# A change to a kernel

A Trainium2 kernel in raw Bass. Each change is traced through the code before it is run; then its result is given, and at the end why.

## The inputs

From the reference program:

~~~python
kernel_name = 'mk_conv_preact_d4_conv_nhwc128_3249d6'
~~~

The reference program's inputs, by name, type and shape:

~~~text
x: float32 [4, 128, 128, 128]
L0_conv_A_kernel: float32 [128, 7, 7]
L0_conv_B_kernel: float32 [128, 7, 7]
L0_conv_gate_A_kernel: float32 [128, 7, 7]
L0_conv_gate_B_kernel: float32 [128, 7, 7]
L0_conv_W_out: float32 [128, 128]
L0_conv_b_out: float32 [128]
L1_conv_Wa1: float32 [128, 16]
L1_conv_ba1: float32 [16]
L1_conv_Wa2: float32 [128, 16]
L1_conv_ba2: float32 [16]
L1_conv_Wb1: float32 [128, 16]
L1_conv_bb1: float32 [16]
L1_conv_Wb2: float32 [128, 16]
L1_conv_bb2: float32 [16]
L1_conv_ln2_g: float32 [16]
L1_conv_ln2_b: float32 [16]
L1_conv_Wg: float32 [128, 128]
L1_conv_bg: float32 [128]
L1_conv_Wz: float32 [16, 128]
L1_conv_bz: float32 [128]
L2_conv_Wix: float32 [128, 128]
L2_conv_Wim: float32 [128, 128]
L2_conv_Wfx: float32 [128, 128]
L2_conv_Wfm: float32 [128, 128]
L2_conv_Wcx: float32 [128, 128]
L2_conv_Wcm: float32 [128, 128]
L2_conv_Wox: float32 [128, 128]
L2_conv_Wom: float32 [128, 128]
L2_conv_bi: float32 [1, 128]
L2_conv_bf: float32 [1, 128]
L2_conv_bc: float32 [1, 128]
L2_conv_bo: float32 [1, 128]
L3_conv_W: float32 [9, 128, 128]
~~~

## The kernel

This version passes the check below. Parts that the changes do not touch are left out, as marked.

~~~python
# ... lines 1 to 6 stand in the diff
ACT = mybir.ActivationFunctionType
AX = mybir.AxisListType
B, H, W, C = 4, 128, 128, 128
P = 128
PLANE = H * W
TILE = 512
ROWS = TILE // W
TILES = PLANE // TILE
GROUP = 4
GN_EPS = 1e-5
SA = 64.0
SW = 64.0
DESCALE = 1.0 / (SA * SW)
class Names:
    def __init__(self, nc, stage):
        self.nc, self.stage, self.stack, self.sems = nc, stage, ExitStack(), []
        self.stack.callback(self.clear)
    def sb(self, name, shape, dt=F32):
        return self.stack.enter_context(self.nc.sbuf_tensor(f"{self.stage}_{name}", shape, dt))
    def ps(self, name, shape, dt=F32):
        return self.stack.enter_context(self.nc.psum_tensor(f"{self.stage}_{name}", shape, dt))
    def sem(self, name):
        self.sems.append(self.nc.alloc_semaphore(f"{self.stage}_{name}"))
        return self.sems[-1]
    def clear(self):
        if self.sems:
            self.nc.clear_and_free_semaphores(self.sems)
            self.nc.all_engine_barrier()
def group_matrix(nc, pool, zeros_done, g):
    nc.gpsimd.memset(g[:, :], 1.0 / GROUP).then_inc(zeros_done, 1)
    pool.wait_ge(zeros_done, 1)
    v = g[:, :].rearrange("c (q r) -> c q r", r=GROUP)
    nc.gpsimd.affine_select(out=v, in_=v, compare_op=ALU.is_ge, fill=0.0, base=0,
                            pattern=[[-GROUP, P // GROUP], [0, GROUP]], channel_multiplier=1).then_inc(zeros_done, 1)
    pool.wait_ge(zeros_done, 2)
    nc.gpsimd.affine_select(out=v, in_=v, compare_op=ALU.is_ge, fill=0.0, base=GROUP - 1,
                            pattern=[[GROUP, P // GROUP], [0, GROUP]], channel_multiplier=-1).then_inc(zeros_done, 1)
def group_norm_coefficients(nc, n, stats, coef, gain, first_loads):
    own = Names(nc, n.stage)
    with own.stack:
        st = own.sb("gn_st", [C, B, TILES * 6])
        mv = own.sb("gn_mv", [C, B, 2])
        mom = own.sb("gn_mom", [C, 2, B])
        mg = own.sb("gn_mg", [C, 2, B])
        t = own.sb("gn_t", [C, 6, B])
        g = own.sb("gn_group", [C, C])
        pm = own.ps("gn_pm", [C, 512])
        loaded, group_ready, moments, averaged, var_ready, root_ready, step = (
            n.sem(f"gn_{x}") for x in ("loaded", "group_ready", "moments", "averaged", "var_ready", "root_ready", "step"))
        with nc.Block() as block:
            @block.sync
            def _(sp):
                sp.dma_start(st[:, :, :], stats).then_inc(loaded, 16)
                first_loads(sp)
            @block.gpsimd
            def _(pool):
                group_matrix(nc, pool, group_ready, g)
            @block.tensor
            def _(pe):
                pe.wait_ge(group_ready, 3)
                pe.wait_ge(moments, 1)
                nc.tensor.matmul(pm[:, 0:2 * B], g[:, :], mom[:, :, :].rearrange("c a b -> c (a b)"),
                                 start=True, stop=True).then_inc(averaged, 1)
            @block.scalar
            def _(act):
                act.wait_ge(var_ready, 1)
                nc.scalar.activation(t[:, 2, :], t[:, 1, :], ACT.Sqrt).then_inc(root_ready, 1)
            @block.vector
            def _(dve):
                done = [0]
                def link(ins):
                    done[0] += 1
                    ins.then_inc(step, 1)
                    dve.wait_ge(step, done[0])
                dve.wait_ge(loaded, 16)
                for b in range(B):
                    last = nc.vector.bn_aggr(mv[:, b, :], st[:, b, :])
                link(last)
                nc.vector.tensor_copy(mom[:, 0, :], mv[:, :, 0])
                link(nc.vector.tensor_tensor(t[:, 0, :], mv[:, :, 0], mv[:, :, 0], ALU.mult))
# ... lines 87 to 107 left out
KS = 7
R = KS // 2
# ... lines 110 to 112 left out
SIDE = 2 * KS - 1
def around(side):
    return [(H - side // 2, 0, side // 2), (0, side // 2, side // 2 + 1)]
def stage_origin(nc, raw, gsum, ka, coef0, hf):
    n = Names(nc, "org")
    with n.stack:
        a32 = n.sb("a32", [C, KS, KS])
        co = n.sb("co", [C, B, 2])
        v = n.sb("v", [C, 6, B, KS, KS])
        sp_ = n.sb("sp", [C, 2, B, KS, KS])
        (in_w, in_h, done, sig_go, sig_done, ready, stored) = (
            n.sem(s) for s in ("in_w", "in_h", "done", "sig_go", "sig_done", "ready", "stored"))
        hf_t = hf.rearrange("c (b h w) -> c b h w", b=B, h=H)
        near = around(KS)
        with nc.Block() as block:
# ... lines 128 to 153 left out
            def _(dve):
                count = [0]
                def link(ins):
                    count[0] += 1
                    ins.then_inc(done, 1)
                    dve.wait_ge(done, count[0])
# ... lines 160 to 167 left out
                dve.sem_inc(sig_go, 1)
# ... lines 169 to 172 left out
                dve.sem_inc(sig_go, 1)
# ... lines 174 to 186 left out
def stage_mix(nc, x, hf, w_out, b_out, x1, stats1):
# ... lines 188 to 191 left out
    with n.stack:
# ... lines 193 to 202 left out
        with own.stack:
            pb = own.ps("pb", [C, TILE])
# ... lines 205 to 234 left out
        acc = [n.ps(f"acc{k}", [C, TILE]) for k in range(4)]
# ... lines 236 to 241 left out
        with nc.Block() as block:
# ... lines 243 to 296 left out
            def _(dve):
                def rest(i, k):
                    for u in range(2):
                        cols = slice(u * TILE, (u + 1) * TILE)
                        dve.wait_ge(hi_done, i * 4 + (2 * k + u + 1))
                        nc.vector.scalar_tensor_tensor(hl[:, k, cols], hin[:, k, cols], SA, hh[:, k, cols],
# ... lines 303 to 318 left out
            def _(pe):
                def pair(i, k, first):
                    pe.wait_ge(x_in[k], i * 16 + 16)
                    for u in range(2):
                        cols = slice(u * TILE, (u + 1) * TILE)
# ... lines 324 to 329 left out
                        for a, b in ((wh, hh), (wh, hl), (wl, hh)):
                            last = nc.tensor.matmul(acc[2 * k + u][:, :], a[:, :], b[:, k, cols], start=False,
                                                    stop=(a is wl), skip_group_check=True)
# ... lines 333 to 343 left out
SUMS = 2 * KS
WP = W + 2 * R
def load_channels(eng, x, xg, x_in, cg, piece):
    b, half = divmod(piece, 2)
    cols = slice(half * (W // 2), (half + 1) * (W // 2))
    eng.dma_start(xg[:, bass.ds((cg % 2) * B + b, 1), cols, :].rearrange("h a w c -> h (a w) c"),
                  x.rearrange("b h w c -> h b w c")[:, b, cols, bass.ds(cg * CG, CG)]).then_inc(x_in[b], 16)
def stage_ahead(nc, x, kb, kg, kga, taps, xg, x_in, taps_stored, raw, gsum):
    n = Names(nc, "ahd")
    M = B * SIDE
    with n.stack:
        k32 = n.sb("k32", [C, 2, KS, KS])
        dbl = n.sb("dbl", [C, 2, 2, KS, 2 * PER], F16)
        rot = n.sb("rot", [C, PER, 2 * SUMS, PER], F16)
        xp = n.sb("xp", [M, SIDE, C])
        ident = n.sb("ident", [P, P])
        ga = n.sb("ga", [C, KS * KS])
        pat = n.sb("pat", [C, SIDE * B, SIDE])
        acc = n.sb("acc", [C, KS * B, KS])
        SPLIT = TILE // M
        pt = n.ps("pt", [C, 2 * TILE])
        k_in, cleared, hi_done, lo_done, rotated, in_x, in_w, ident_ready, turned, done = (
            n.sem(s) for s in ("k_in", "cleared", "hi_done", "lo_done", "rotated", "in_x", "in_w", "ident_ready",
                               "turned", "done"))
        with nc.Block() as block:
# ... lines 369 to 395 left out
                for k in range(SIDE):
                    at = k * M if k < SPLIT else TILE + (k - SPLIT) * M
                    last = nc.tensor.transpose(pt[:, at:at + M], xp[:, k, :], ident[0:M, 0:M])
                last.then_inc(turned, 1)
            @block.vector
            def _(dve):
                count = [0]
                def link(ins):
                    count[0] += 1
                    ins.then_inc(done, 1)
                    dve.wait_ge(done, count[0])
                nc.vector.memset(dbl[:, :, :, :, :], 0.0).then_inc(cleared, 1)
                dve.wait_ge(cleared, 1)
                dve.wait_ge(k_in, 32)
                for k in range(2):
                    src = k32[:, k, :, :].rearrange("c i j -> c j i")
                    last = nc.vector.tensor_scalar(dbl[:, 0, k, :, 0:KS], src, SW, None, ALU.mult)
                last.then_inc(hi_done, 1)
                dve.wait_ge(hi_done, 1)
                for k in range(2):
                    src = k32[:, k, :, :].rearrange("c i j -> c j i")
                    last = nc.vector.scalar_tensor_tensor(dbl[:, 1, k, :, 0:KS], src, SW, dbl[:, 0, k, :, 0:KS],
                                                          ALU.mult, ALU.subtract)
                last.then_inc(lo_done, 1)
                dve.wait_ge(lo_done, 1)
                d = dbl[:, :, :, :, :].rearrange("c a k j m -> c (a k j) m")
                nc.vector.tensor_copy(d[:, :, PER:2 * PER], d[:, :, 0:PER]).then_inc(lo_done, 1)
                dve.wait_ge(lo_done, 2)
                for p in range(PER):
                    s = (R - p) % PER
                    last = nc.vector.tensor_copy(rot[:, p, :, :], d[:, :, s:s + PER])
                last.then_inc(rotated, 1)
                dve.wait_ge(in_w, 16)
                nc.vector.reduce_sum(gsum[:, :], ga[:, :], AX.X)
                dve.wait_ge(turned, 1)
                pf = pat[:, :, :].rearrange("c m s -> c (m s)")
                nc.vector.tensor_copy(pf[:, 0:SPLIT * M], pt[:, 0:SPLIT * M])
                link(nc.vector.tensor_copy(pf[:, SPLIT * M:SIDE * M], pt[:, TILE:TILE + (SIDE - SPLIT) * M]))
                bufs = (raw, acc)
                for i in range(KS):
                    for j in range(KS):
                        k = i * KS + j
                        win = pat[:, (KS - 1 - j) * B:(SIDE - j) * B, KS - 1 - i:SIDE - i]
                        if k == 0:
                            link(nc.vector.tensor_scalar(bufs[0][:, :, :], win, ga[:, 0:1], None, ALU.mult))
                        else:
                            link(nc.vector.scalar_tensor_tensor(bufs[k % 2][:, :, :], win, ga[:, k:k + 1],
                                                                bufs[1 - k % 2][:, :, :], ALU.mult, ALU.add))
def stage_depthwise(nc, x, xg, x_in, taps, taps_stored, coef0, hf):
    n = Names(nc, "dw")
    with n.stack:
        xn = n.sb("xn", [H, GROUP, B, W])
        xh = n.sb("xh", [H, 2, GROUP, B, WP], F16)
        xl = n.sb("xl", [H, 2, GROUP, B, WP], F16)
        vt = n.sb("v", [H, 2, GROUP, 2 * SUMS, PER], F16)
        circ = n.sb("circ", [H, 2, 2 * SUMS, H], F16)
        mask = n.sb("mask", [H, H], F16)
        mk = n.sb("mk", [H, 3, H])
        ones = n.sb("ones", [H, H])
        e = n.sb("e", [H, 2, B * W])
        bt = n.sb("bt", [H, 2, B * W])
        ln = n.sb("ln", [H, 2, B * W])
        so = n.sb("so", [H, 2, B * W])
        NG = QG * B
        bs = n.sb("bs", [H, NG, 6])
        mom = n.sb("mom", [H, 2, NG])
        sq = n.sb("sq", [H, 3, NG])
        mg = n.sb("mg", [H, 2, NG])
        t = n.sb("t", [H, 6, NG])
        coef = n.sb("coef", [H, NG, 2])
        gate_ps = [n.ps(f"gate{k}", [H, B * W]) for k in range(2)]
        val_ps = [n.ps(f"val{k}", [H, B * W]) for k in range(2)]
        pm = n.ps("pm", [H, TILE])
        v_in = [n.sem(f"v_in{k}") for k in range(2)]
        stored = [n.sem(f"stored{k}") for k in range(2)]
        (mask_parts, mask_ready, xn_done, hi_done, lo_done, xh_wrapped, xl_wrapped, circ_ready, gate_done, val_done, e_ready,
         cap_done, sig_done, bt_done, abs_done, lge_done, exp_done, ln_done, so_ready, stats_step, moments, averaged,
         var_ready, root_ready, coef_ready, coef_stored) = (
            n.sem(s) for s in (
                "mask_parts", "mask_ready", "xn_done", "hi_done", "lo_done", "xh_wrapped", "xl_wrapped", "circ_ready", "gate_done",
# ... lines 476 to 481 stand in the diff
        with nc.Block() as block:
            @block.sync
            def _(sp):
                def load_x(cg, piece):
                    load_channels(sp, x, xg, x_in, cg, piece)
                def load_v(q, s):
                    src = taps[:, bass.ds(q * GROUP, GROUP), :].rearrange("p c n -> p (c n)")
                    sp.dma_start(vt[:, s, :, :, :].rearrange("p c n m -> p (c n m)"),
                                 src.partition_broadcast(H // PER)).then_inc(v_in[s], 16)
                def store_coef(cg):
                    sp.wait_ge(coef_ready, cg + 1)
                    sp.dma_start(coef0[bass.ds(cg, 1), :], coef[0:1, :, :].rearrange("p g s -> p (g s)")
                                 ).then_inc(coef_stored, 16)
                def body(cg, first=False, ahead=True, last=False):
                    for g in range(QG):
                        if not (last and g == QG - 1):
                            if not (first and g == 0):
                                sp.wait_ge(circ_ready, cg * CG + g * PERQ)
                            load_v(cg * QG + (g + 1), (g + 1) % 2)
                        if g == QG - 1 and ahead:
                            sp.wait_ge(xn_done, (cg + 1) * (QG * B))
                            sp.wait_ge(hi_done, (cg + 1) * (QG * B))
                        for r in range(PERQ):
                            c = cg * CG + (g * PERQ + r)
                            sp.wait_ge(so_ready, c + 1)
                            sp.dma_start(hf_t[:, bass.ds(c, 1), :, :].rearrange("h a b w -> h (a b) w"),
                                         so[:, r % 2, :].rearrange("h (b w) -> h b w", b=B)).then_inc(stored[r % 2], 16)
                            if g == QG - 1 and ahead:
                                load_x(cg + 2, r)
                            if g == 0 and not first and not last:
                                load_x(cg + 1, PERQ + r)
                        if g == QG - 1 and not last:
                            store_coef(cg + 1)
                sp.wait_ge(taps_stored, 16)
                load_v(0, 0)
                for b in range(B):
                    sp.wait_ge(x_in[b], 32)
                for piece in range(2 * B):
                    load_x(1, piece)
                store_coef(0)
                body(0, first=True)
                with sp.Fori(1, NCG - 2) as cg:
                    body(cg)
                body(NCG - 2, ahead=False)
                body(NCG - 1, ahead=False, last=True)
                for k in range(2):
                    sp.wait_ge(stored[k], 16 * C // 2)
                sp.wait_ge(coef_stored, 16 * NCG)
            @block.gpsimd
            def _(pool):
                nc.gpsimd.memset(mk[:, :, :], 1.0).then_inc(mask_parts, 1)
                pool.wait_ge(mask_parts, 1)
                nc.gpsimd.affine_select(out=mk[:, 0, :], in_=mk[:, 0, :], compare_op=ALU.is_ge, fill=0.0, base=R,
                                        pattern=[[1, H]], channel_multiplier=-1).then_inc(mask_parts, 1)
                nc.gpsimd.affine_select(out=mk[:, 1, :], in_=mk[:, 1, :], compare_op=ALU.is_ge, fill=0.0,
                                        base=-(H - R), pattern=[[-1, H]], channel_multiplier=1).then_inc(mask_parts, 1)
                nc.gpsimd.affine_select(out=mk[:, 2, :], in_=mk[:, 2, :], compare_op=ALU.is_ge, fill=0.0,
                                        base=-(H - R), pattern=[[1, H]], channel_multiplier=-1).then_inc(mask_parts, 1)
                pool.wait_ge(mask_parts, 4)
                nc.gpsimd.affine_select(out=mk[:, 0, :], in_=mk[:, 0, :], compare_op=ALU.is_ge, fill=0.0, base=R,
                                        pattern=[[-1, H]], channel_multiplier=1).then_inc(mask_parts, 1)
                def split(q, s):
                    for b in range(B):
                        pool.wait_ge(hi_done, q * B + (b + 1))
                        pool.wait_ge(xn_done, q * B + (b + 1))
                        nc.gpsimd.tensor_tensor(xl[:, s, :, b, R:R + W], xn[:, :, b, :], xh[:, s, :, b, R:R + W],
                                                ALU.subtract).then_inc(lo_done, 1)
                    rest = lambda at, src: nc.gpsimd.tensor_tensor(
                        xl[:, s, :, :, at:at + R], xn[:, :, :, src:src + R], xh[:, s, :, :, R + src:2 * R + src],
                        ALU.subtract)
                    rest(0, W - R)
                    rest(R + W, 0).then_inc(xl_wrapped, 1)
                with pool.Fori(0, QUADS // 2) as i:
                    split(i * 2, 0)
# ... lines 556 to 574 stand in the diff
                                     start=True, stop=True).then_inc(averaged, 1)
# ... lines 576 to 585 stand in the diff
                        quad(cg * QG + g, g % 2, first and g == 0, cg + 1 if g == QG - 2 and not last else None)
                load(0, first=True)
                with pe.Fori(1, NCG - 1) as cg:
                    load(cg)
                load(NCG - 1, last=True)
            @block.scalar
            def _(act):
                def norm(q, slot, g, s):
                    for b in range(B):
                        k = g * B + b
                        nc.scalar.activation(xh[:, s, :, b, R:R + W],
                                             xg[:, bass.ds(slot * B + b, 1), :, g * GROUP:(g + 1) * GROUP
                                                ].rearrange("h a w c -> h c (a w)"),
                                             ACT.Identity, bias=coef[:, k, 1:2], scale=coef[:, k, 0:1]
                                             ).then_inc(hi_done, 1)
                    act.wait_ge(hi_done, (q + 1) * B)
                    rows = xh[:, s, :, :, :].rearrange("h c b w -> h (c b) w")
                    nc.scalar.activation(rows[:, :, 0:R], rows[:, :, W:W + R], ACT.Copy)
                    nc.scalar.activation(rows[:, :, W + R:WP], rows[:, :, R:2 * R], ACT.Copy).then_inc(xh_wrapped, 1)
                def gate(c, k):
                    act.wait_ge(gate_done, c + 1)
                    nc.scalar.activation(e[:, k, :], gate_ps[k][:, :], ACT.Exp, scale=-DESCALE).then_inc(e_ready, 1)
                def sigmoid(c, k):
                    act.wait_ge(cap_done, c + 1)
                    nc.scalar.activation(e[:, k, :], e[:, k, :], ACT.Ln, bias=1.0).then_inc(lge_done, 1)
                    act.wait_ge(lge_done, c + 1)
                    nc.scalar.activation(e[:, k, :], e[:, k, :], ACT.Exp, scale=-1.0).then_inc(sig_done, 1)
                def log1p(c, k):
                    act.wait_ge(bt_done, c + 1)
                    nc.scalar.activation(ln[:, k, :], bt[:, k, :], ACT.Abs).then_inc(abs_done, 1)
                    act.wait_ge(abs_done, c + 1)
                    nc.scalar.activation(ln[:, k, :], ln[:, k, :], ACT.Exp, scale=-1.0).then_inc(exp_done, 1)
                    act.wait_ge(exp_done, c + 1)
                    nc.scalar.activation(ln[:, k, :], ln[:, k, :], ACT.Ln, bias=1.0).then_inc(ln_done, 1)
                def root(cg):
                    act.wait_ge(var_ready, cg + 1)
                    nc.scalar.activation(t[:, 2, :], t[:, 1, :], ACT.Sqrt).then_inc(root_ready, 1)
                    act.preload_act_table_set("natural_log_exp_and_others")
                def body(cg, first=False, last=False):
                    for g in range(QG):
                        for r in range(PERQ):
                            c = cg * CG + (g * PERQ + r)
                            if r == 1 and not (last and g == QG - 1):
                                q = cg * QG + (g + 1)
                                if not (first and g == 0):
                                    act.wait_ge(val_done, (q - 1) * PERQ)
                                if g == QG - 1:
                                    act.wait_ge(coef_ready, cg + 2)
                                norm(q, (cg + (g == QG - 1)) % 2, (g + 1) % QG, (g + 1) % 2)
                            gate(c, r % 2)
                            if g == QG - 2 and r == 2 and not last:
                                root(cg + 1)
                            sigmoid(c, r % 2)
                            log1p(c, r % 2)
                root(0)
                act.wait_ge(coef_ready, 1)
                norm(0, 0, 0, 0)
                body(0, first=True)
                with act.Fori(1, NCG - 1) as cg:
                    body(cg)
                body(NCG - 1, last=True)
            @block.vector
            def _(dve):
                def stat(cg, slot, k):
                    b, g = divmod(k, QG)
                    if g == 0:
                        dve.wait_ge(x_in[b], cg * 32 + 32)
                    k = g * B + b
                    nc.vector.bn_stats(bs[:, k, :], xg[:, bass.ds(slot * B + b, 1), :, g * GROUP:(g + 1) * GROUP
                                                       ].rearrange("h a w c -> h (a w) c")).then_inc(stats_step, 1)
                def coefficients(cg):
                    base = cg * (NG + LINKS) + NG
                    count = [0]
                    def link(ins):
                        count[0] += 1
                        ins.then_inc(stats_step, 1)
                        dve.wait_ge(stats_step, base + count[0])
                    dve.wait_ge(stats_step, base)
                    me, mo, ve, vo = bs[:, :, 1], bs[:, :, 4], bs[:, :, 2], bs[:, :, 5]
                    link(nc.vector.tensor_tensor(mom[:, 0, :], me, mo, ALU.add))
# ... lines 666 to 678 left out
                    dve.sem_inc(coef_ready, 1)
# ... lines 680 to 685 left out
                def circulants(s, u, k):
                    taps_ = vt[:, s, u, :, :].unsqueeze(2).broadcast_to([H, 2 * SUMS, H // PER, PER])
                    m = mask[:, :].rearrange("h (a m) -> h a m", m=PER).unsqueeze(1).broadcast_to(
                        [H, 2 * SUMS, H // PER, PER])
                    nc.vector.tensor_tensor(circ[:, k, :, :].rearrange("h n (a m) -> h n a m", m=PER), taps_, m,
                                            ALU.mult).then_inc(circ_ready, 1)
# ... lines 692 to 694 left out
                def value(c, k):
                    dve.wait_ge(val_done, c + 1)
                    dve.wait_ge(sig_done, c + 1)
                    nc.vector.scalar_tensor_tensor(bt[:, k, :], val_ps[k][:, :], DESCALE, e[:, k, :],
                                                   ALU.mult, ALU.mult).then_inc(bt_done, 1)
                def softplus(c, k, reused):
                    dve.wait_ge(ln_done, c + 1)
                    if reused is not None:
                        dve.wait_ge(stored[k], reused)
                    nc.vector.scalar_tensor_tensor(so[:, k, :], bt[:, k, :], 0.0, ln[:, k, :], ALU.max, ALU.add
                                                   ).then_inc(so_ready, 1)
                def body(cg, first=False, last=False):
                    nslot = (cg + 1) % 2
                    for g in range(QG):
                        for r in range(PERQ):
                            start, end = first and g == 0 and r == 0, last and g == QG - 1 and r == PERQ - 1
                            c = cg * CG + (g * PERQ + r)
                            if not start:
                                value(c - 1, (r + 1) % 2)
                            if not end:
                                if r == PERQ - 1:
                                    s = (g + 1) % 2
                                    dve.wait_ge(v_in[s], (cg * (QG // 2) + (g + 1) // 2) * 16 + 16)
                                if not start:
                                    dve.wait_ge(val_done, c)
                                circulants((g + (r == PERQ - 1)) % 2, (r + 1) % PERQ, (r + 1) % 2)
                            if not start:
                                early = first and g == 0 and r < 3
                                softplus(c - 1, (r + 1) % 2,
                                         None if early else (cg * (CG // 2) + (g * PERQ + r - 1) // 2) * 16)
# ... lines 725 to 733 left out
                            if not last and 2 <= g < 6:
                                for k in range(2):
                                    stat(cg + 1, nslot, ((g - 2) * PERQ + r) * 2 + k)
# ... lines 737 to 768 left out
def stage_triangle(nc, x1, stats1, wa, ba, wb, bb, ln_g, ln_b, wg, bg, wz, bz, x2, stats2):
# ... lines 770 to 772 left out
    GR = 16
# ... lines 774 to 776 left out
    with n.stack:
# ... lines 778 to 792 left out
        with own.stack:
# ... lines 794 to 805 left out
            pz = own.ps("pz", [C, TILE])
            w_in, made, step, summed, moved = (own.sem(s) for s in ("w_in", "made", "step", "summed", "moved"))
            LOADS = 5 + 8 + 2 * JB
            STEPS = 11
            def dram_tiles(v, i, k):
                rows = halves_of(v[:, bass.ds(i * (4 * TILE), 4 * TILE)])
                return rows[:, :, k * TILE:(k + 1) * TILE]
            def first_loads(sp):
# ... lines 814 to 816 left out
                for k, (ws, bs) in enumerate(((wa, ba), (wb, bb))):
# ... lines 818 to 829 left out
            with nc.Block() as block:
                @block.sync
                def _(sp):
                    sp.wait_ge(step, STEPS)
# ... lines 834 to 856 left out
                def _(dve):
                    count = [0]
                    def link(ins):
                        count[0] += 1
                        ins.then_inc(step, 1)
                        dve.wait_ge(step, count[0])
# ... lines 863 to 883 left out
        xh = n.sb("xh", [C, PLANE], F16)
        xl = n.sb("xl", [C, PLANE], F16)
# ... lines 886 to 902 left out
        gps = [n.ps(f"g{k}", [C, TILE]) for k in range(2)]
        pps = n.ps("p", [P, 2 * TILE])
        pbanks = [pps[:, k * TILE:(k + 1) * TILE] for k in range(2)]
        turn_ps = pbanks + [g[:, :] for g in gps]
        zps = n.ps("z", [P, ZN])
# ... lines 908 to 920 left out
        with nc.Block() as block:
            @block.sync
            def _(sp):
# ... lines 924 to 927 left out
                def load_r(i, k, reused=True):
                    if reused:
# ... lines 930 to 934 left out
                sp.sem_inc(stored[0], 16)
                sp.sem_inc(stored[1], 16)
# ... lines 937 to 963 left out
            def _(pool):
                with pool.Fori(0, B * NB) as i:
                    for tt in range(2 * PT):
# ... lines 967 to 969 left out
                        nc.gpsimd.tensor_tensor(plane_tile(xl, j, tt), halves_of(xn[:, tt, :]),
                                                plane_tile(xh, j, tt), ALU.subtract).then_inc(lo_done, 1)
                def gated(i, tt):
                    T = (B - 1) * TILES + (i * (2 * PT) + tt)
                    k, u = divmod(tt, PT)
# ... lines 975 to 984 left out
            def _(pe):
                def products(out, parts, first=True, **kw):
                    for p, (a, b) in enumerate(parts):
# ... lines 988 to 1011 left out
                def rows(b, i, first, start):
                    xhi, xli = (v[:, bass.ds(i * (2 * PT * TILE), 2 * PT * TILE)] for v in (xh, xl))
                    def project_tile(tt):
                        for r in (2 * tt, 2 * tt + 1, JB + 2 * tt, JB + 2 * tt + 1):
                            cols = slice(r * W, (r + 1) * W)
                            last = project(r, xhi[:, cols], xli[:, cols])
                        return last
                    for tt in range(2 * PT):
# ... lines 1020 to 1025 left out
                        xht, xlt = plane_tile(xh, i, tt), plane_tile(xl, i, tt)
# ... lines 1027 to 1036 left out
                def triangle(b, first):
# ... lines 1038 to 1048 left out
                    for c in range(CI):
                        q, u = divmod(c, CQ)
# ... lines 1051 to 1063 left out
                def batch(b, first=False):
                    rows(b, 0, first, True)
                    with pe.Fori(1, NB) as i:
                        rows(b, i, first, False)
# ... lines 1068 to 1077 left out
            def _(act):
                def hi(b, i, k, start=False):
# ... lines 1080 to 1083 left out
                    for u in range(PT):
                        scale = coef[:, bass.ds(b, 1), 0:1].rearrange("c a s -> c (a s)")
                        shift = coef[:, bass.ds(b, 1), 1:2].rearrange("c a s -> c (a s)")
                        nc.scalar.activation(plane_tile(xh, i, k * PT + u), slot_tile(xin, k, u), ACT.Identity,
# ... lines 1088 to 1100 left out
                def halve(n_):
                    act.wait_ge(p_summed, n_ + 1)
                    act.wait_ge(ab_done, n_ + 1)
# ... lines 1104 to 1113 left out
                def batch(b, first=False, last=False):
                    hi(b, 0, 1, start=first)
                    sig(b, 0, 0, first)
                    with act.Fori(1, NB) as i:
                        hi(b, i, 0)
                        sig(b, i - 1, 1, first)
                        hi(b, i, 1)
# ... lines 1121 to 1132 left out
                    if not last:
                        hi(b + 1, 0, 0)
                    if not first:
                        act.wait_ge(o_summed, b * TILES)
                    for u in range(2):
                        rows = slice(u * (H // 2), (u + 1) * (H // 2))
                        act.wait_ge(zc_done, b * 2 + (u + 1))
                        nc.scalar.activation(zq[:, u * (ZN // 2):(u + 1) * (ZN // 2)],
                                             zc[:, rows, :].rearrange("j i c -> j (i c)"), ACT.Square
# ... lines 1142 to 1145 left out
                    for q in range(4):
                        cols = slice(q * TILE, (q + 1) * TILE)
                        act.wait_ge(z_turned, b * 4 + (q + 1))
                        nc.scalar.activation(znh[:, cols], zps[:, cols], ACT.Copy, scale=SA).then_inc(znh_done, 1)
                act.sem_inc(ab_done, 1)
                act.sem_inc(al_done, 1)
                hi(0, 0, 0, start=True)
# ... lines 1153 to 1168 left out
            def _(dve):
                def outer(b, i, tt):
                    T = b * TILES + (i * (2 * PT) + tt)
                    k, u = divmod(tt, PT)
# ... lines 1173 to 1178 left out
                def add(b, i, tt):
                    T = b * TILES + (i * (2 * PT) + tt)
                    k, u = divmod(tt, PT)
# ... lines 1182 to 1186 left out
                def stat(b, i, tt):
                    T = b * TILES + (i * (2 * PT) + tt)
                    k, u = divmod((tt - 1) % (2 * PT), PT)
# ... lines 1190 to 1197 left out
                def multiply(n_):
                    dve.wait_ge(half_done, n_ + 1)
# ... lines 1200 to 1202 left out
                def group(b, i):
                    dve.wait_ge(ab_done, b * NGR + i + 2)
                    src = sa[:, :, :, :].rearrange("p q r c -> p q (r c)")
                    hi, lo = (v[:, :, bass.ds(i * GR, GR), :].rearrange("p q r c -> p q (r c)") for v in (ah, al))
                    nc.vector.tensor_scalar(hi, src, SA, None, ALU.mult).then_inc(ah_done, 1)
                    dve.wait_ge(ah_done, b * NGR + i + 1)
                    nc.vector.scalar_tensor_tensor(lo, src, SA, hi, ALU.mult, ALU.subtract).then_inc(al_done, 1)
                def rest_of_b(b):
                    for q in range(CI // CQ):
                        dve.wait_ge(bh_done, b * (CI // CQ) + (q + 1))
                        cs = slice(q * CQ, (q + 1) * CQ)
# ... lines 1214 to 1216 left out
                def normalise(b):
# ... lines 1218 to 1224 left out
                    halves = [slice(u * (H // 2), (u + 1) * (H // 2)) for u in range(2)]
                    zv = zps[:, :].rearrange("j (c i) -> j i c", i=H)
                    for rows in halves:
                        link(nc.vector.reduce_sum(zs[:, 0, rows], zv[:, rows, :], AX.X))
                        nc.vector.scalar_tensor_tensor(
                            zc[:, rows, :], zs[:, 0, rows].unsqueeze(2).broadcast_to([P, H // 2, CI]), -1.0 / CI,
                            zv[:, rows, :], ALU.mult, ALU.add).then_inc(zc_done, 1)
                    for u, rows in enumerate(halves):
                        dve.wait_ge(sq_done, b * 2 + (u + 1))
                        last = nc.vector.reduce_sum(
                            zs[:, 2, rows], zq[:, u * (ZN // 2):(u + 1) * (ZN // 2)].rearrange("j (i c) -> j i c", c=CI), AX.X)
# ... lines 1236 to 1244 left out
                    for q in range(4):
                        rows = slice(q * (H // 4), (q + 1) * (H // 4))
                        nc.vector.tensor_tensor(zc[:, rows, :], zc[:, rows, :],
                                                zs[:, 3, rows].unsqueeze(2).broadcast_to([P, H // 4, CI]),
                                                ALU.mult).then_inc(zn_done, 1)
                    dve.wait_ge(g_done, b * TILES + TILES)
                    for q in range(4):
                        cols = slice(q * TILE, (q + 1) * TILE)
                        dve.wait_ge(znh_done, b * 4 + (q + 1))
                        nc.vector.scalar_tensor_tensor(znl[:, cols], zps[:, cols], SA, znh[:, cols],
# ... lines 1255 to 1285 left out
def stage_lstm(nc, x2, stats2, wx, wm, bias, x3, stats3):
    n = Names(nc, "lstm")
    HALF = B // 2
    N = HALF * W
# ... lines 1290 to 1294 left out
    with n.stack:
# ... lines 1296 to 1302 left out
        xh = n.sb("xh", [C, 2, B, TILE], F16)
        xl = n.sb("xl", [C, 2, B, TILE], F16)
# ... lines 1305 to 1334 left out
        z = [[n.ps(f"z{q}{s}", [C, GATES * N]) for s in range(2)] for q in range(2)]
# ... lines 1336 to 1353 left out
        with nc.Block() as block:
# ... lines 1355 to 1380 left out
            def _(pe):
                def x_part(k, r, q):
                    hi = xh[:, k, q * HALF:(q + 1) * HALF, r * W:(r + 1) * W]
                    lo = xl[:, k, q * HALF:(q + 1) * HALF, r * W:(r + 1) * W]
                    for g in range(GATES):
                        w = GATE_W[g]
                        for p, (a, b) in enumerate(((wh, hi), (wh, lo), (wl, hi))):
# ... lines 1388 to 1427 left out
            def _(act):
# ... lines 1429 to 1433 left out
                def norm(i, k, b):
                    if b == 0:
                        act.wait_ge(x_in[k], i * 16 + 16)
                    nc.scalar.activation(xh[:, k, b, :], xin[:, k, b, :], ACT.Identity, bias=coef[:, b, 1:2],
# ... lines 1438 to 1527 left out
            def _(pool):
                def split(i, k, b):
                    pool.wait_ge(hi_done, (i * 2 + k) * B + (b + 1))
                    pool.wait_ge(xn_done, (i * 2 + k) * B + (b + 1))
                    nc.gpsimd.tensor_tensor(xl[:, k, b, :], xn[:, b, :], xh[:, k, b, :],
                                            ALU.subtract).then_inc(xl_done, 1)
                def residual(i, k, r, q, reused=True):
                    pool.wait_ge(h_done[q], i * (2 * ROWS) + (k * ROWS + r + 1))
                    if r == 0 and q == 0:
                        if reused:
# ... lines 1538 to 1540 left out
                    cols = slice(q * N, (q + 1) * N)
                    nc.gpsimd.tensor_tensor(xout[:, k, r, cols], h[:, q, r % 2, :], xres[:, k, r, cols],
                                            ALU.add).then_inc(x3_rows, 1)
                def tile(i, k, first=False, last=False, reused=True):
                    for r in range(ROWS):
                        for q in range(2):
                            if r > 0 or q > 0:
                                residual(i, k, r - (q == 0), 1 - q, reused)
# ... lines 1549 to 1554 left out
                tile(0, 0, first=True, reused=False)
                tile(0, 1, reused=False)
# ... lines 1557 to 1564 left out
def stage_rowconv(nc, x3, stats3, w_conv, out):
    n = Names(nc, "rc")
    PADW = W + 2 * PAD
    HALF = B // 2
    NEW_SCALE = SA * SW
    with n.stack:
# ... lines 1571 to 1606 left out
        conv_ps = [n.ps(f"conv{k}", [C, 512]) for k in range(2)]
        tr_ps = [n.ps(f"tr{k}", [P, 512]) for k in range(2)]
# ... lines 1609 to 1620 left out
        with nc.Block() as block:
# ... lines 1622 to 1628 left out
            def _(pe):
                def conv(t, k):
                    if t is not None:
                        pe.wait_ge(carry_ready[k], t)
                    for tap in range(TAPS):
                        for part, (w, c) in enumerate(((wh, ch), (wh, cl), (wl, ch))):
# ... lines 1635 to 1639 left out
                def turn(t, slot, reused=True):
                    pe.wait_ge(fin_ready, t + 1)
                    if reused:
# ... lines 1643 to 1658 left out
            def _(dve):
                def tile(i, k, first):
# ... lines 1661 to 1666 left out
                    for r in range(ROWS):
                        t = i * (2 * ROWS) + (k * ROWS + r)
                        s = r % 2
                        cols = slice(r * W, (r + 1) * W)
                        for q in range(2):
                            bs = slice(q * HALF, (q + 1) * HALF)
                            dve.wait_ge(conv_done[q], t + 1)
                            nc.vector.scalar_tensor_tensor(
                                new[:, s, q, :, :], conv_ps[q][:, 0:HALF * W].rearrange("c (b w) -> c b w", b=HALF),
                                0.0, rowx[:, k, bs, cols], ALU.max, ALU.add).then_inc(new_ready[q], 1)
# ... lines 1677 to 1685 left out
                        last = nc.vector.scalar_tensor_tensor(
                            fin[:, s, :, :], new[:, s, :, :, :].rearrange("c q b w -> c (q b) w"), 1.0 / NEW_SCALE,
                            xin[:, k, :, cols], ALU.mult, ALU.add)
                        last.then_inc(fin_ready, 1)
                    dve.wait_ge(fin_ready, i * (2 * ROWS) + (k + 1) * ROWS)
                    dve.sem_inc(x_used, 1)
# ... lines 1692 to 1713 left out
def conv_preact_stack(nc, a, out):
    scratch = lambda name, shape, dt=F32: nc.dram_tensor(name, shape, dt, kind="Internal").ap()
    taps = scratch("taps", (PER, C, 2 * SUMS * PER), F16)
# ... lines 1717 to 1722 left out
    with kept.stack:
        raw = kept.sb("raw", [C, KS * B, KS])
# ... lines 1725 to 1740 left out
def kernel(**inputs):
    import numpy as _np
    import concourse.bacc as _bacc
    from concourse import mybir as _mybir
    from concourse.bass_utils import run_bass_kernel_spmd as _run
# ... lines 1746 to 1748 left out
        array = _np.ascontiguousarray(value)
# ... lines 1750 to 1756 left out
~~~

## The check

Each version is built for the chip and then run in the instruction-level simulator with its race detector on. The run must end, and the outputs must be finite and agree with the reference within bounds. A version can fail by a data race, a semaphore race, a deadlock, NaN or inf, wrong values, a read of memory that it has not written, or a refusal by the build. The simulator fills memory that was never written with NaN and refuses most reads of bytes that still belong to an earlier tile. The race detector takes semaphore waits and drains, with what follows from them, as order. Queue order serves between TensorE's matmuls and transposes, except in the row-tile case below; on another engine it does not order a compute instruction's write after an earlier compute instruction's read, whatever the distance. It also counts as data races, when nothing orders them, two engines on one PSUM bank and 32-partition quadrant, reads included; two matmuls from different row tiles of one tiling mode into one bank and quadrant; and two Pool instructions in which different Q7 cores both read or both write the same 16 partitions, the cores being counted from each operand's start partition. A wait on an engine's compute instruction covers its earlier compute instructions. Most reads of SBUF or PSUM bytes last written under another tensor's name are refused, padding included.

## Change 1, to the kernel above

~~~diff
--- before.py
+++ after.py
@@ -1,6 +1,7 @@
 import concourse.bass as bass
 import concourse.mybir as mybir
 from contextlib import ExitStack
+import itertools
 F32 = mybir.dt.float32
 F16 = mybir.dt.float16
 ALU = mybir.AluOpType
@@ -476,6 +477,8 @@
                 "val_done", "e_ready", "cap_done", "sig_done", "bt_done", "abs_done", "lge_done", "exp_done", "ln_done",
                 "so_ready", "stats_step", "moments", "averaged", "var_ready", "root_ready", "coef_ready",
                 "coef_stored"))
+        pe_may_go = n.sem("pe_may_go")
+        low_done = n.sem("low_done")
         hf_t = hf.rearrange("c (b h w) -> h c b w", b=B, h=H)
         PERQ = GROUP
         LINKS = 5 + 9
@@ -556,19 +559,41 @@
                     split(i * 2 + 1, 1)
             @block.tensor
             def _(pe):
-                def channel(c, s, u, k, reused):
-                    pe.wait_ge(circ_ready, c + 1)
-                    if reused:
-                        pe.wait_ge(bt_done, c - 1)
-                    for kern, ps, done in ((0, gate_ps, gate_done), (1, val_ps, val_done)):
-                        for j in range(KS):
-                            hi = circ[:, k, kern * KS + j, :]
-                            lo = circ[:, k, SUMS + kern * KS + j, :]
-                            cols = slice(KS - 1 - j, KS - 1 - j + W)
-                            for p, (a, b) in enumerate(((hi, xh), (hi, xl), (lo, xh))):
-                                last = nc.tensor.matmul(ps[k][:, :], a, b[:, s, u, :, cols],
-                                                        start=(j == 0 and p == 0), stop=(j == KS - 1 and p == 2))
-                        last.then_inc(done, 1)
+                def half_bank(step, rows, s):
+                    u, kern = divmod(step, 2)
+                    k, ps = u % 2, (gate_ps, val_ps)[kern]
+                    for j in range(KS):
+                        cols = slice(KS - 1 - j, KS - 1 - j + W)
+                        hi, lo = kern * KS + j, SUMS + kern * KS + j
+                        for p, (row, x) in enumerate(((hi, xh), (hi, xl), (lo, xh))):
+                            for out in (slice(0, H // 2), slice(H // 2, H)):
+                                yield (ps[k][out, :], circ[rows, k, row, out], x[rows, s, u, :, cols],
+                                       rows.start == 0 and j == 0 and p == 0, rows.start > 0 and j == KS - 1 and p == 2)
+                def steps(q, s, first, avg):
+                    low, high = slice(0, H // 2), slice(H // 2, H)
+                    for step in range(2 * PERQ + 2):
+                        u, kern = divmod(step, 2)
+                        if kern == 0 and u < PERQ:
+                            c = q * PERQ + u
+                            pe.wait_ge(circ_ready, c + 1)
+                            if not (first and u < 2):
+                                pe.wait_ge(bt_done, c - 1)
+                        if step >= 2:
+                            pe.wait_ge(low_done, q * (2 * PERQ) + step - 1)
+                        pe.sem_inc(pe_may_go, 1)
+                        front = half_bank(step, low, s) if step < 2 * PERQ else iter(())
+                        back = half_bank(step - 2, high, s) if step >= 2 else iter(())
+                        for n_ in range(KS * 3):
+                            for o, a, b, start, stop in itertools.islice(front, 2):
+                                last_low = nc.tensor.matmul(o, a, b, start=start, stop=stop)
+                            for o, a, b, start, stop in itertools.islice(back, 2):
+                                last_high = nc.tensor.matmul(o, a, b, start=start, stop=stop)
+                        if step < 2 * PERQ:
+                            last_low.then_inc(low_done, 1)
+                        if step >= 2:
+                            last_high.then_inc((gate_done, val_done)[kern], 1)
+                        if avg is not None and step == 6:
+                            average(avg)
                 def average(cg):
                     pe.wait_ge(moments, cg + 1)
                     nc.tensor.matmul(pm[:, 0:2 * NG], ones[:, :], mom[:, :, :].rearrange("h a g -> h (a g)"),
@@ -576,10 +601,7 @@
                 def quad(q, s, first=False, avg=None):
                     pe.wait_ge(xh_wrapped, q + 1)
                     pe.wait_ge(xl_wrapped, q + 1)
-                    for u in range(PERQ):
-                        channel(q * PERQ + u, s, u, u % 2, not (first and u < 2))
-                        if avg is not None and u == 2:
-                            average(avg)
+                    steps(q, s, first, avg)
                 average(0)
                 def load(cg, first=False, last=False):
                     for g in range(QG):
~~~

### Trace

1. Hunks in order.
   - Import: `itertools`.
   - Semaphores: `pe_may_go` and `low_done` in stage_depthwise.
   - PE body: `channel` (42 matmuls, K=128, M=128) becomes `half_bank` plus `steps`. Each product is cut into K rows 0-63 / 64-127 and output partitions 0-63 / 64-127. It touches the banks gate0, val0, gate1, val1 and reads circ, xh, xl. It waits on circ_ready, bt_done and low_done, and increments pe_may_go, low_done, gate_done and val_done.
   - `quad`: calls `steps`, and `average` moves to just after step 6.

2. Products. `half_bank(step, rows, s)` takes u, kern = divmod(step, 2).
   - hi row is `kern * KS + j`, lo row is `SUMS + kern * KS + j`, and cols are as in the removed code.
   - The generator yields 7*3*2 = 42 items. The loop runs KS*3 = 21 trips taking two each, so front and back are both exhausted.
   - Low plus high rows sum to the full K=128 contraction, so the value is unchanged apart from fp32 addition order.

3. Operands. `circ[rows, k, row, out]` is [64, 64] and `x[rows, s, u, :, cols]` is [64, 4, 128]. The output is [64, 512] at partition 0 or 64, one bank. All starts are 0 or 64, which the Trainium skill allows as tile positions (TensorE page, packing small matmuls). lhsT and rhs start on the same partition. Output is fp32 and input is fp16, as before.

4. Flags. `start` is true only for low rows at j=0, p=0, once per output half. Does the second start clear the first half's bits? The PSUM page of the Trainium skill puts the clear at bank x quadrants written. Out 0:64 clears quadrants 0-1 and 64:128 clears 2-3, so they are disjoint. High rows never start; they add onto bits that the low rows set. Stop falls on the last high product. Front and back in one step have different banks, so no start hits an open group.

5. Row-tile conflict, back after front. Step s front writes bank s%4; the same bank's high rows come at step s+2.
   - Step 2, q=0: `low_done >= 1`, and the first increment is step 0's last low matmul.
   - Step 9, q=0: the wait is for 8, which is step 7's.
   - q=5, step 2: the wait is for 41; five quads gave 40, and step 0 gives 41.
   
   PE alone increments, eight per quad, so no other increment can meet the wait. Ordered.

6. Row-tile conflict within one step. Front is bank s%4 and back is (s-2)%4: different. Front of s against back of s-1, bank (s-3)%4: different. Back of s against front of s-1: different. The two output halves share a bank but belong to one row tile and different column tiles, on disjoint quadrants.

7. Row-tile conflict, front after an older back. Front of step 4 (channel 2, gate0) follows the back of step 2 (channel 0, gate0).
   - At step 4, c=2: `pe.wait_ge(bt_done, c - 1)` is 1. That increment is `value(0)`, which waited `val_done` 1, raised by the last high matmul of step 3. A wait covers earlier ones, so step 2 is covered too.
   - Step 5 (val0) is covered by the same wait.
   - Next quad, step 0, c=4: bt_done 3 means channel 2 is finished. Step 2, c=5: bt_done 4 means channel 3 is finished (its high rows ran at steps 8 and 9).
   - The skipped waits, first and u<2, meet banks with no earlier use in this stage.

8. Readers. ACT reads gate after `gate_done`, now at steps 2, 4, 6, 8; DVE reads val after `val_done` at 3, 5, 7, 9. `(gate_done, val_done)[kern]` uses the front's kern, but step and step-2 have the same parity. That gives four each per quad. The low rows were waited for before the high ones began. The readers' bank is not written again until the bt_done wait; value(c) itself waits sig_done, so it follows ACT's gate read.

9. circ overwrite. Channel c-1's high rows read `circ[(c-1)%2]` until step 2u+1. `circulants` for c+1 waits `val_done >= c`, whose increment is on the last high val matmul of channel c-1. Closed. xh slots: `norm(q)` waits `val_done >= (q-1)*4`, all of quad q-2. Pool's xl write waits on hi_done, which follows that wait on ACT. No step crosses quads.

10. New coupling: could PE hang? Channel c now finishes only after step 2(u+1) passes circ_ready c+2 and bt_done c.
    - DVE iteration c prints `value(c - 1, ...)`, then wait val_done c, then circulants for c+1.
    - value(c-1) needs val_done c, i.e. channel c-1's high val at step 2u+1, before the step that waits; sig_done(c-1) needs gate at step 2u. Both precede.
    - The cap producer is in lines left out; its call cannot be placed from the page. Anything at 725-733 comes after circulants(c+1).
    - The last channel of a quad finishes at steps 8 and 9, with only low_done waits.

11. `average(avg)` after step 6 instead of after channel 2. Step 6 requires circ_ready for channel 3 and bt_done of channel 1. Might DVE sit in `coefficients` before making those? The call is left out. ACT's printed order bounds it: `root(cg + 1)` stands after gate(2), behind log1p(1), which waits bt_done of value(1), the first DVE item in iteration r=2. Coefficients blocked on root_ready any earlier would already have hung the passing kernel. In iteration 2 circulants(3) precede the omitted block. Then step 6 runs, gate_done for channel 2 rises, and the average follows. ACT reaches root after gate(2). No cycle.

12. `norm` at r=1 of quad q-1 needs val_done 4(q-1), given by step 9 of quad q-2. Then PE's step 0 of quad q waits xh_wrapped, whose producer needs no later PE work. In g=7 of every channel group but the last, coef_ready follows the average made in g=6.

13. `pe_may_go` is incremented ten times per quad, 320 in all, and never waited on. low_done reaches 256. Both are created by `n.sem` and cleared with the others after the block. Two more semaphores is a small growth. `average` is defined after `steps` but is called later, from the closure. `last_low` and `last_high` are bound before each use.

14. Weighing: the riskiest access is the high-row matmul into a bank that low rows just wrote. It is closed by `pe.wait_ge(low_done, q * (2 * PERQ) + step - 1)`, and the reverse direction by the bt_done wait. The remaining risk is the omitted DVE lines and the group bookkeeping. The forecast is that the version passes.

Verdict before the run: it passes the check (chance of passing: 85 in 100).

### Result

The version passed the check. It also gave the right result on a Trainium2 chip.

## Why change 1 passed

A near version failed with a data race:

~~~text
PsumBankConflict: PSUM bank conflict (core 0): PE WRITE(dw_gate0) and the earlier PE WRITE(dw_gate0) both use PSUM bank 0, partitions 0-31, and nothing orders them: the earlier instruction is PE instruction #55 and engine PE is only synchronized with PE instructions through #14. PSUM collision: two Tensor Engine matmuls from different row tiles (stationary operands at SBUF partitions 0 and 64, tiling mode 64x64) write the same PSUM bank quadrant (partitions 0-63 and 0-63) without ordering. The PE array runs different row tiles of one tiling mode concurrently; on trn2 this is NRT error 1004 (PSUM_COLLISION) at 4 or more fp32 columns per matmul and silently wrong sums at 1-2 columns.
[cut]
~~~

From that version to this one:

~~~diff
--- before.py
+++ after.py
@@ -478,4 +478,6 @@
                 "so_ready", "stats_step", "moments", "averaged", "var_ready", "root_ready", "coef_ready",
                 "coef_stored"))
+        pe_may_go = n.sem("pe_may_go")
+        low_done = n.sem("low_done")
         hf_t = hf.rearrange("c (b h w) -> h c b w", b=B, h=H)
         PERQ = GROUP
@@ -570,5 +572,5 @@
                 def steps(q, s, first, avg):
                     low, high = slice(0, H // 2), slice(H // 2, H)
-                    for step in range(2 * PERQ + 1):
+                    for step in range(2 * PERQ + 2):
                         u, kern = divmod(step, 2)
                         if kern == 0 and u < PERQ:
@@ -577,13 +579,18 @@
                             if not (first and u < 2):
                                 pe.wait_ge(bt_done, c - 1)
+                        if step >= 2:
+                            pe.wait_ge(low_done, q * (2 * PERQ) + step - 1)
+                        pe.sem_inc(pe_may_go, 1)
                         front = half_bank(step, low, s) if step < 2 * PERQ else iter(())
-                        back = half_bank(step - 1, high, s) if step else iter(())
-                        last = None
+                        back = half_bank(step - 2, high, s) if step >= 2 else iter(())
                         for n_ in range(KS * 3):
-                            for stream in (front, back):
-                                for o, a, b, start, stop in itertools.islice(stream, 2):
-                                    last = nc.tensor.matmul(o, a, b, start=start, stop=stop)
-                        if step:
-                            last.then_inc((val_done, gate_done)[kern], 1)
+                            for o, a, b, start, stop in itertools.islice(front, 2):
+                                last_low = nc.tensor.matmul(o, a, b, start=start, stop=stop)
+                            for o, a, b, start, stop in itertools.islice(back, 2):
+                                last_high = nc.tensor.matmul(o, a, b, start=start, stop=stop)
+                        if step < 2 * PERQ:
+                            last_low.then_inc(low_done, 1)
+                        if step >= 2:
+                            last_high.then_inc((gate_done, val_done)[kern], 1)
                         if avg is not None and step == 6:
                             average(avg)
~~~

The easiest place to break is the high-row matmul, which adds into a PSUM bank that the low-row matmuls have just written. The two use stationary operands at partitions 0 and 64, so they are different row tiles. The rule, from the message, the stated check and the PSUM page, is that queue order does not order two row tiles of one tiling mode writing one bank and quadrant.

Here `pe.wait_ge(low_done, q * (2 * PERQ) + step - 1)` stands before `half_bank(step - 2, high, s)`. At step 2 of quad 0 it asks for 1, which `last_low.then_inc(low_done, 1)` raised at the end of step 0. Front and back of one step, or of adjacent steps, use different banks. Reuse of a bank by low rows waits on `bt_done`, behind the older high rows.

The near version had `half_bank(step - 1, high, s)` and no `low_done`. Its step 1 therefore sent high rows into gate0 right after step 0's low rows. The message names two writes of `dw_gate0`, from partitions 0 and 64, and says nothing orders them. PE instruction #55 is likely one of step 0's last low matmuls; the message does not say which.

Output halves are on disjoint quadrants, so each `start` clears only its own bits.

The trace in hindsight. The forecast was right. Step 5 decided it, with steps 6 and 7 covering the other bank pairs. The recount agrees: waits of 1, 8 and 41 are met by steps 0, 7 and 0, two front and two back matmuls in each of 21 trips use up 42 each, and `low_done` gains eight per quad. 

Step 10 left the cap producer open, and step 11 placed the coefficients call by inference from ACT's order; both rest on left-out DVE lines. The finished simulator run settles that neither deadlocks in it. The doubt in step 14 about the group bookkeeping is settled too: the finished simulator run raised nothing on the two interleaved groups. The chip run gave the right result.

To carry over. When a matmul's contraction is split over row tiles of one tiling mode that accumulate into one PSUM bank and quadrant, check for a completion wait or an explicit drain between the tiles in both directions: high rows after low rows, and the next low rows after the old high rows. Check also that matmuls from different row tiles of one tiling mode, interleaved between waits, use different banks or quadrants.
